# A change to a kernel

A Trainium2 kernel in raw Bass. Each change is traced through the code before it is run; then its result is given, and at the end why.

## The inputs

From the reference program:

~~~python
kernel_name = 'mk_prb_d1_jaxref_r4_ac90a2'
_drawn_inputs = setup_inputs
def setup_inputs(seed: int=0):
    np.random.seed(seed)
    _w = jnp.asarray
    def _L0_attn_setup():
        import jax, jax.numpy as jnp
        import numpy as np
        EMBED_DIM = 256
        NUM_HEADS = 16
        HEAD_DIM = EMBED_DIM // NUM_HEADS
        B, T = (2, 512)
        key = jax.random.key(seed)
        ks = jax.random.split(key, 7)
        s = 0.02
        return {'x': jax.random.normal(ks[0], (B, T, EMBED_DIM), dtype=jnp.float32), 'Wq': jax.random.normal(ks[1], (EMBED_DIM, EMBED_DIM), dtype=jnp.float32) * s, 'bq': jax.random.normal(ks[2], (EMBED_DIM,), dtype=jnp.float32) * s, 'Wkv': jax.random.normal(ks[3], (2 * HEAD_DIM, EMBED_DIM), dtype=jnp.float32) * s, 'bkv': jax.random.normal(ks[4], (2 * HEAD_DIM,), dtype=jnp.float32) * s, 'Wo': jax.random.normal(ks[5], (EMBED_DIM, EMBED_DIM), dtype=jnp.float32) * s, 'bo': jax.random.normal(ks[6], (EMBED_DIM,), dtype=jnp.float32) * s}
    _L0_attn_in = _L0_attn_setup()
    def _L0_ffn_setup():
        import jax, jax.numpy as jnp
        import numpy as np
        from jax import lax
        TOP_K = 1
        key = jax.random.key(seed)
        ks = jax.random.split(key, 9)
        B, N, C = (4, 512, 256)
        E, L, R = (6, 100, 16)
        return {'feats': jax.random.normal(ks[0], (B, N, C), jnp.float32), 'A': jax.random.normal(ks[1], (E, L, R), jnp.float32) * 0.05, 'B': jax.random.normal(ks[2], (E, R, C), jnp.float32) * 0.05, 'w_gate': jax.random.normal(ks[3], (C, E), jnp.float32) * 0.02, 'wt_w': jax.random.normal(ks[4], (C, C), jnp.float32) * (1.0 / np.sqrt(C)), 'wt_b': jax.random.normal(ks[5], (C,), jnp.float32) * 0.01, 'wd_w': jax.random.normal(ks[6], (C, C), jnp.float32) * (1.0 / np.sqrt(C)), 'wd_b': jax.random.normal(ks[7], (C,), jnp.float32) * 0.01, 'scale': jnp.full((1,), 0.001, jnp.float32)}
    _L0_ffn_in = _L0_ffn_setup()
    _d = {'L0_attn_x': _L0_attn_in['x'], 'L0_attn_Wq': _L0_attn_in['Wq'], 'L0_attn_bq': _L0_attn_in['bq'], 'L0_attn_Wkv': _L0_attn_in['Wkv'], 'L0_attn_bkv': _L0_attn_in['bkv'], 'L0_attn_Wo': _L0_attn_in['Wo'], 'L0_attn_bo': _L0_attn_in['bo'], 'L0_ffn_A': _L0_ffn_in['A'], 'L0_ffn_B': _L0_ffn_in['B'], 'L0_ffn_w_gate': _L0_ffn_in['w_gate'], 'L0_ffn_wt_w': _L0_ffn_in['wt_w'], 'L0_ffn_wt_b': _L0_ffn_in['wt_b'], 'L0_ffn_wd_w': _L0_ffn_in['wd_w'], 'L0_ffn_wd_b': _L0_ffn_in['wd_b'], 'L0_ffn_scale': _L0_ffn_in['scale']}
    _x0 = _d['L0_attn_x']
    _d['L0_attn_x'] = jax.random.normal(jax.random.fold_in(jax.random.key(seed), 1), (16, 512, 256), dtype=_x0.dtype)
    del _x0
    return _d
def setup_inputs(seed=0):
    import zlib
    import numpy as np
    out = dict(_drawn_inputs(seed))
    spreads = {}
    factors = {'L0_attn_Wq': 8.0,
     'L0_attn_bq': 8.0,
     'L0_attn_Wkv': 8.0,
     'L0_attn_bkv': 8.0,
     'L0_attn_Wo': 8.0,
     'L0_attn_bo': 5.436,
     'L0_ffn_A': 8.0,
     'L0_ffn_B': 8.0,
     'L0_ffn_w_gate': 8.0,
     'L0_ffn_wt_w': 8.0,
     'L0_ffn_wt_b': 8.0,
     'L0_ffn_wd_w': 8.0,
     'L0_ffn_wd_b': 8.0}
    for name, (base, spread) in spreads.items():
        noise = np.random.default_rng([zlib.crc32(name.encode()), seed]).standard_normal(out[name].shape)
        drawn = base * np.exp(spread * noise) if base else spread * noise
        out[name] = jnp.asarray(drawn.astype(out[name].dtype))
    for name, factor in factors.items():
        out[name] = (out[name] * factor).astype(out[name].dtype)
    return out
~~~

## The kernel

This version passes the check below. Parts that the changes do not touch are left out, as marked.

~~~python
from contextlib import ExitStack
import concourse.bass as bass
from concourse import mybir
F32 = mybir.dt.float32
F16 = mybir.dt.float16
BF16 = mybir.dt.bfloat16
I32 = mybir.dt.int32
ALU = mybir.AluOpType
ACT = mybir.ActivationFunctionType
AX = mybir.AxisListType.X
XY = mybir.AxisListType.XY
NB = 16
T = 512
C = 256
H = 16
D = 16
NE = 6
NL = 100
NR = 16
ER = NE * NR
U0, K0, V0, WC = C, C + ER, C + ER + D, C + ER + D + 32
UKW = ER + D
LN_EPS = 1e-5
F32_EPS = 1.1920928955078125e-07
N1, N2 = 4, 3
PR = 12
LB = 44
LV = 12
NT = 64 * NB
SLOT = {
    "load": -100, "stats0": -80, "stats1": -79, "stats2": -78, "stats3": -77, "aggr": -76, "var": -75.4,
    "root": -74.4, "refine": -73.2, "norm": -70.2, "xt0": -57, "xt1": -56.9, "xte0": -56.4, "xte1": -56.3,
    "residual": -55.2, "uk": -53, "uke": -52.4, "ks": -51.2, "kd": -48.2, "q0": -49, "qe0": -48.4, "qs0": -47.2,
    "qw0": -44.2, "vg": -45, "vge": -44.4, "q1": -41, "qe1": -40.4, "qs1": -39.2, "qw1": -36.2, "qread": -18.2,
    "vt": -37, "vte": -36.4, "gate": -34.2, "mask": -31.2, "mk": -29, "mke": -28.4, "utm": -27.2, "s": -21,
    "smax": -20.4, "sexp": -18.2, "ssum": -16.2, "snorm": -15.2, "p": -9, "pte": -8.4, "a": -5, "mm": -4.4,
    "d0": -1, "dexp0": -0.4, "d1": 3, "dexp1": 3.6, "guard0": 4.8, "dlog0": 10.2, "radd0": 11.8,
    "d2": 47, "dexp2": 47.6, "d3": 51, "dexp3": 51.6, "guard1": 52.8, "dlog1": 58.2, "radd1": 59.8,
    "o0": 159, "fo0": 159.6, "st0": 161.2, "o1": 167, "fo1": 167.6, "st1": 169.2,
}
FIRST = {
    "residual": 2.2, "qread": -35, "p": 1.2, "pte": 1.8, "a": 5.2, "mm": 5.8, "d0": 9.2, "dexp0": 9.8,
    "d1": 13.2, "dexp1": 13.8, "guard0": 14.8, "dlog0": 20.2, "radd0": 21.8,
}
LAST = {
    "o0": 125, "fo0": 125.6, "st0": 127.2, "o1": 126, "fo1": 126.6, "st1": 127.6,
}
SETUP = {
    "rng": -72, "rg": -71, "two": -70.5, "bs": -70, "scl": -69.5, "alpha": -60, "bw0": -34, "bwe0": -33.4,
    "bw1": -33.8, "bwe1": -33.3, "w2": -25, "w2e": -24.4,
}
HALF = {"ms": 1.3, "mt": 3.2, "mte": 3.8, "md": 4.4}
QUARTER = {"ot": 63.3, "ow": 64.2}
PARTH = {"lr": 66.2, "or": 66.3, "rec": 68.8, "lw": 69.4, "rb": 72.2, "on": 75.2}
PE_NAMES = ("ab", "pv", "rg", "bs", "bw0", "bw1", "w2", "xt0", "xt1", "uk", "q0", "q1", "vg", "vt", "mk", "s", "p",
            "a", "d0", "d1", "d2", "d3", "mt", "o0", "o1")
ACT_NAMES = ("root", "alpha", "bwe0", "bwe1", "w2e", "xte0", "xte1", "vge", "vte", "mke", "sexp", "pte", "dexp0",
             "dexp1", "dexp2", "dexp3", "dlog0", "dlog1", "mte", "ex", "ot")
DVE_NAMES = ("rng", "two", "scl", "stats0", "stats1", "stats2", "stats3", "aggr", "var", "refine", "uke", "qe0",
             "qe1", "gate", "smax", "ssum", "mm", "mx", "rec", "fo0", "fo1")
POOL_NAMES = ("refine", "norm", "residual", "ks", "qs0", "qs1", "mask", "utm", "snorm", "guard0", "guard1", "radd0",
              "radd1", "ms", "on")
SP_NAMES = ("load", "kd", "qw0", "qw1", "qread", "md", "ow", "lr", "or", "lw", "rb", "st0", "st1")
def slots():
    at = {}
    def put(name, slot, key):
        at.setdefault(name, {})[round(100 * slot)] = key
    for b in range(NB):
# ... lines 69 to 91 left out
    def __init__(self, e):
        self.e, self.seen = e, {}
    def wait_ge(self, sem, value):
        if value > self.seen.get(id(sem), 0):
            self.seen[id(sem)] = value
            self.e.wait_ge(sem, value)
def build(nc, x, wcat, wqT, woT, wtT, wtb, bq, bkv, bo, wdb, As, Am, scale, out):
    ctx = ExitStack()
    with ctx:
        def sb(name, shape, dt=F32):
            return ctx.enter_context(nc.sbuf_tensor(name, shape, dt))
        def ps(name):
            return ctx.enter_context(nc.psum_tensor(name, [128, 512], F32))
        sems = {}
        def S(name):
            if name not in sems:
                sems[name] = ctx.enter_context(nc.semaphore("s_" + name))
            return sems[name]
        X = sb("X", [128, 2, 4, C])
        XN = sb("XN", [128, 2, 4, C])
        Rs = sb("Rs", [128, 5, 4, C])
# ... lines 113 to 122 left out
        xT = sb("xT", [128, 2, 2, T])
        qf = sb("qf", [128, 2, T])
        Qp = sb("Qp", [128, 2, 2, T], F16)
        Q16 = sb("Q16", [128, 2, H, T // 2], F16)
        UK = sb("UK", [128, T])
        KS = sb("KS", [128, 2, T], F16)
        K16 = sb("K16", [128, 3, T], F16)
        VGs = sb("VGs", [128, 128])
        VK = sb("VK", [128, 3, 4, 32])
        G = sb("G", [128, 4, NE])
        UTm = sb("UTm", [128, T])
        mk = sb("mk", [128, 4, ER], BF16)
# ... lines 135 to 146 left out
        PT = sb("PT", [128, T])
# ... lines 148 to 150 left out
        P = sb("P", [128, PR, T])
        M = sb("M", [128, 2, 2, H])
        Ms = sb("Ms", [128, 2, H])
        M2 = sb("M2", [128, 2, 2, H], F16)
        MT = sb("MT", [64, 2, 128], F16)
# ... lines 156 to 158 left out
        Rb = sb("Rb", [128, T])
        Op = sb("Op", [128, T])
        On = sb("On", [128, 2, 2, T])
        OUT = sb("OUT", [128, 2, 2, C])
        wc = sb("wc", [128, 2, WC])
        wq = sb("wq", [128, 2, C])
        wo = sb("wo", [128, 2, C])
        wt = sb("wt", [128, 2, C])
        BW = sb("BW", [128, 2, ER + 1])
# ... lines 168 to 170 left out
        bq_s = sb("bq_s", [128, 2])
        bk_s = sb("bk_s", [128, D])
        ukb = sb("ukb", [128, 1])
# ... lines 174 to 182 left out
        rng = sb("rng", [128, 2])
        two = sb("two", [1, 2])
        fac = sb("fac", [1, 4])
        one = sb("one", [1, 128])
        scl = sb("scl", [128, 4])
# ... lines 188 to 190 left out
        qd = nc.dram_tensor("q_pieces", (2, 2, H, D, T), F16, kind="Internal").ap()
        od = nc.dram_tensor("o_parts", (2, 2, 8, 2, D, T), F32, kind="Internal").ap()
        ld = nc.dram_tensor("l_parts", (4, 8 * T), F32, kind="Internal").ap()
        def bc(ap, n):
            return ap.unsqueeze(len(ap.shape)).to_broadcast(list(ap.shape) + [n])
        at = slots()
        def due(name, n):
            return at[name].get(n)
        def ticks(*names):
            return sorted({n for name in names for n in at[name]})
        FREED1 = {
            "ab": lambda t: (S("mx"), t + 1), "uk": lambda b: (S("uke"), b + 1), "s": lambda b: (S("sd"), b + 1),
            "q0": lambda b: (S("qe"), 2 * b + 1), "q1": lambda b: (S("qe"), 2 * b + 2),
            "a": lambda b: (S("mm"), b + 1), "rg": lambda b: (S("two"), 1), "bs": lambda b: (S("scl"), 1),
            "o0": lambda b: (S("fo"), 2 * b + 1), "o1": lambda b: (S("fo"), 2 * b + 2),
            "d0": lambda b: (S("cx"), 4 * b + 1), "d1": lambda b: (S("cx"), 4 * b + 2),
            "d2": lambda b: (S("cx"), 4 * b + 3), "d3": lambda b: (S("cx"), 4 * b + 4),
        }
# ... lines 209 to 214 left out
        }
        def turns(freed, first, last):
            return sorted((n, name, key) for name in freed for n, key in at[name].items()
                          if name != "ab" or first <= key < last)
        TURNS = (turns(FREED1, 0, NT), turns(FREED2, LB, NT + LB))
        TURN = tuple({(name, key): k for k, (_, name, key) in enumerate(t)} for t in TURNS)
        def bank1(name, key):
            return R1[TURN[0][name, key] % N1]
        def bank2(name, key):
            return R2[TURN[1][name, key] % N2]
        def before1(name, key):
            k = TURN[0][name, key] - N1
            return FREED1[TURNS[0][k][1]](TURNS[0][k][2]) if k >= 0 else (S("id"), 0)
        def before2(name, key):
            k = TURN[1][name, key] - N2
            return FREED2[TURNS[1][k][1]](TURNS[1][k][2]) if k >= 0 else (S("id"), 0)
        def halves(ap):
            return ap.rearrange("p (i c) -> p i c", i=2)
        block = ctx.enter_context(nc.Block())
        @block.tensor
        def _(e):
            w = Engine(e)
            for n in ticks(*PE_NAMES):
                if (t := due("ab", n)) is not None:
                    u = t - LB
                    if t < NT:
                        b = t // 64
                        if t == 0:
                            w.wait_ge(S("qf"), 96)
                        if t == 16 or t and t % 64 == 0:
                            w.wait_ge(S(f"qr_{b % 2}"), 96 * (b // 2 + 1))
                        if t % 64 == 0:
                            w.wait_ge(S("kd"), 96 * (b + 1))
                        w.wait_ge(*before1("ab", t))
                    if u >= 0:
# ... lines 250 to 295 left out
                if due("w2", n) is not None:
# ... lines 297 to 299 left out
                    for c in range(2):
                        mm = e.matmul(bank2("w2", 0)[0:ER + 1, 0:C], BW[:, c, :], wc[:, c, 0:C],
                                      start=(c == 0), stop=(c == 1))
                    mm.then_inc(S("w2"))
                for c in range(2):
                    if (b := due(f"xt{c}", n)) is not None:
# ... lines 306 to 309 left out
                            mm = e.transpose(bank2(f"xt{c}", b)[:, 128 * i:128 * i + 128],
                                             XN[:, b % 2, i, 128 * c:128 * c + 128], idf[:, :])
                        mm.then_inc(S("xt"))
                if (b := due("uk", n)) is not None:
                    w.wait_ge(*before1("uk", b))
                    w.wait_ge(S("xte"), 2 * b + 2)
                    w.wait_ge(S("wcs"), 1)
                    for c in range(2):
                        mm = e.matmul(bank1("uk", b)[0:UKW, :], wc[:, c, U0:U0 + UKW], xT[:, b % 2, c, :],
                                      start=(c == 0), stop=(c == 1))
                    mm.then_inc(S("uk"))
                for g in range(2):
                    if (b := due(f"q{g}", n)) is not None:
                        w.wait_ge(*before1(f"q{g}", b))
                        w.wait_ge(S("xte"), 2 * b + 2)
                        w.wait_ge(S("wqs"), 1)
                        for c in range(2):
                            mm = e.matmul(bank1(f"q{g}", b)[:, :], wq[:, c, 128 * g:128 * g + 128], xT[:, b % 2, c, :],
                                          start=(c == 0), stop=(c == 1))
                        mm.then_inc(S("q"))
                if (b := due("vg", n)) is not None:
                    w.wait_ge(*before2("vg", b))
                    w.wait_ge(S("xte"), 2 * b + 2)
                    for c in range(2):
                        for i in range(4):
                            mm = e.matmul(bank2("vg", b)[32 * i:32 * i + 32, 0:128], wc[:, c, V0:V0 + 32],
                                          xT[:, b % 2, c, 128 * i:128 * i + 128], start=(c == 0), stop=(c == 1))
                    mm.then_inc(S("vg"))
                if (b := due("vt", n)) is not None:
                    w.wait_ge(*before2("vt", b))
                    w.wait_ge(S("vge"), b + 1)
                    e.transpose(bank2("vt", b)[:, 0:128], VGs[:, :], idf[:, :]).then_inc(S("vt"))
                if (b := due("mk", n)) is not None:
                    w.wait_ge(*before2("mk", b))
                    w.wait_ge(S("mk"), b + 1)
                    o = bank2("mk", b)[:, :].bitcast(BF16)
                    for i in range(4):
# ... lines 347 to 368 left out
                for t in range(4):
                    if (b := due(f"d{t}", n)) is not None:
                        dst = bank1(f"d{t}", b)[:, 0:C]
                        w.wait_ge(*before1(f"d{t}", b))
                        w.wait_ge(S("xte"), 2 * b + 2)
                        w.wait_ge(S("mm"), b + 1)
                        w.wait_ge(S("w2e"), 1)
# ... lines 376 to 381 left out
                if (g := due("mt", n)) is not None:
                    w.wait_ge(*before2("mt", g))
                    w.wait_ge(S("m2"), g + 1)
                    e.transpose(bank2("mt", g)[:, :].bitcast(F16)[0:64, 0:128],
                                M2[:, :, :, :].rearrange("p a k h -> p (a k h)"), idh[:, :]).then_inc(S("mt"))
                for k in range(2):
                    if (b := due(f"o{k}", n)) is not None:
                        dst = bank1(f"o{k}", b)
                        w.wait_ge(*before1(f"o{k}", b))
                        w.wait_ge(S("on"), 2 * b + 2)
                        w.wait_ge(S("wo"), 64)
                        for i in range(2):
                            t = 2 * k + i
                            for part in range(2):
                                mm = e.matmul(dst[:, C * i:C * i + C], On[:, b % 2, part, 128 * t:128 * t + 128],
                                              wo[:, part, :], start=(part == 0), stop=(part == 1))
                        mm.then_inc(S("o"))
        @block.scalar
        def _(e):
            w = Engine(e)
            e.preload_act_table_set("natural_log_exp_and_others")
            alpha = e.alloc_register("alpha")
            for n in ticks(*ACT_NAMES):
# ... lines 405 to 410 left out
                if due("alpha", n) is not None:
                    w.wait_ge(S("scl"), 1)
                    e.reg_load(alpha, scl[0:1, 2:3].bitcast(I32))
                for h in range(2):
# ... lines 415 to 478 left out
        def _(e):
# ... lines 480 to 494 left out
            for n in ticks(*DVE_NAMES):
# ... lines 496 to 512 left out
                    e.tensor_reduce(two[:, :], bank1("rg", 0)[0:1, 0:256].rearrange("p (k n) -> p k n", k=2), AX,
                                    ALU.max).then_inc(S("t0"))
# ... lines 515 to 524 left out
                    e.tensor_scalar(fac[:, 0:2], fac[:, 0:2], 2.0 ** 11, None, ALU.mult).then_inc(S("two"))
                if due("scl", n) is not None:
                    w.wait_ge(S("bs"), 1)
                    e.tensor_copy(scl[:, 0:3], bank1("bs", 0)[:, 0:3]).then_inc(S("scl"))
# ... lines 529 to 547 left out
                if (b := due("var", n)) is not None:
                    w.wait_ge(S("mvd"), b + 1)
                    w.wait_ge(S("ry"), b)
                    e.tensor_scalar(ve[:, :], mv[:, :, 1], LN_EPS, None, ALU.add).then_inc(S("ve"))
                if (b := due("refine", n)) == 0:
                    w.wait_ge(S("y0"), 1)
# ... lines 554 to 556 left out
                    w.wait_ge(S("y3"), 1)
                    e.tensor_scalar(y4[:, :], y3[:, :], -0.5, 1.5, ALU.mult, ALU.add).then_inc(S("y4"))
                    w.wait_ge(S("y4"), 1)
                    e.tensor_tensor(rstd[:, :], y4[:, :], y0[:, :], ALU.mult).then_inc(S("ry"))
                if (b := due("uke", n)) is not None:
                    w.wait_ge(S("uk"), b + 1)
                    w.wait_ge(S("bks"), 1)
                    w.wait_ge(S("utm"), b)
                    w.wait_ge(S("kl"), b)
                    e.tensor_scalar(UK[0:UKW, :], bank1("uk", b)[0:UKW, :], ukb[0:UKW, 0:1], None,
                                    ALU.add).then_inc(S("uke"))
                for g in range(2):
                    if (b := due(f"qe{g}", n)) is not None:
                        w.wait_ge(S("q"), 2 * b + g + 1)
                        w.wait_ge(S("bqs"), 1)
                        w.wait_ge(S("ql"), 2 * (b - 1) + g + 1)
                        e.tensor_scalar(qf[:, g, :], bank1(f"q{g}", b)[:, :], bq_s[:, g:g + 1], None,
                                        ALU.add).then_inc(S("qe"))
                if (b := due("gate", n)) is not None:
                    w.wait_ge(S("gt"), b + 1)
                    e.tensor_reduce(gmx[:, :], G[:, :, :], AX, ALU.max).then_inc(S("g0"))
# ... lines 578 to 585 left out
                    w.wait_ge(S("g3"), b + 1)
                    w.wait_ge(S("mk"), b)
                    e.tensor_tensor(oh[:, :, :], gw[:, :, :], bc(gm2[:, :], NE), ALU.is_equal).then_inc(S("oh"))
                if (b := due("smax", n)) is not None:
# ... lines 590 to 594 left out
                    e.tensor_tensor(Sd[:, :, :], s4, bc(smx[:, :], NL), ALU.subtract).then_inc(S("sd"))
# ... lines 596 to 601 left out
                if (b := due("mm", n)) is not None:
                    w.wait_ge(S("ma"), b + 1)
                    w.wait_ge(S("mke"), b + 1)
                    w.wait_ge(S("ones"), 5)
                    w.wait_ge(S("d"), 4 * b)
                    e.tensor_tensor(MmT[0:ER + 1, :], bank1("a", b)[0:ER + 1, :], mkT[0:ER + 1, :],
                                    ALU.mult).then_inc(S("mm"))
                if (t := due("mx", n)) is not None:
                    w.wait_ge(S("a"), t + 1)
                    w.wait_ge(S("m2"), t // 32 - 1)
                    e.tensor_reduce(M[:, t // 32 % 2, t % 2, t % 32 // 2:t % 32 // 2 + 1], bank1("ab", t)[:, :], AX,
                                    ALU.max, negate=True).then_inc(S("mx"))
                if (nh := due("rec", n)) is not None:
                    w.wait_ge(S("lr"), 16 * (nh + 1))
                    w.wait_ge(S("lw"), 16 * nh)
                    e.reciprocal(Rc[:, :], Lc[:, :]).then_inc(S("rec"))
                for k in range(2):
                    if (b := due(f"fo{k}", n)) is not None:
                        w.wait_ge(S("o"), 2 * b + k + 1)
                        w.wait_ge(S("r2"), 2 * b + k + 1)
                        w.wait_ge(S(f"st_{k}"), 16 * b)
                        e.tensor_tensor(OUT[:, k, :, :], halves(bank1(f"o{k}", b)[:, :]),
                                        Rs[:, b % 5, 2 * k:2 * k + 2, :], ALU.add).then_inc(S("fo"))
        @block.gpsimd
        def _(e):
            w = Engine(e)
# ... lines 628 to 634 left out
            for n in ticks(*POOL_NAMES):
                if (b := due("refine", n)):
# ... lines 637 to 640 left out
                    w.wait_ge(S("y3"), b + 1)
                    e.tensor_scalar(y4[:, :], y3[:, :], -0.5, 1.5, ALU.mult, ALU.add).then_inc(S("y4"))
                    w.wait_ge(S("y4"), b + 1)
                    e.tensor_tensor(rstd[:, :], y4[:, :], y0[:, :], ALU.mult).then_inc(S("ry"))
                if (b := due("norm", n)) is not None:
# ... lines 646 to 651 left out
                    for i in range(4):
                        e.tensor_scalar(XN[:, b % 2, i, :], X[:, b % 2, i, :], nmu[:, i:i + 1], rstd[:, i:i + 1],
                                        ALU.add, ALU.mult).then_inc(S("xn"))
                if (b := due("residual", n)) is not None:
                    w.wait_ge(S("xn"), 4 * b + 4)
                    w.wait_ge(S("fo"), 2 * (b - 4))
                    e.tensor_tensor(Rs[:, b % 5, :, :], X[:, b % 2, :, :], XN[:, b % 2, :, :],
                                    ALU.add).then_inc(S("r0"))
                    w.wait_ge(S("r0"), b + 1)
                    w.wait_ge(S("bo"), 16)
                    e.tensor_tensor(Rs[:, b % 5, :, :], Rs[:, b % 5, :, :],
                                    bo_s[:, :].unsqueeze(1).to_broadcast([128, 4, C]), ALU.add).then_inc(S("r1"))
                if (b := due("ks", n)) is not None:
                    w.wait_ge(S("uke"), b + 1)
                    w.wait_ge(S("kd"), 96 * b)
                    e.tensor_copy(KS[0:UKW, 0, :], UK[0:UKW, :]).then_inc(S("kh"))
                    w.wait_ge(S("kh"), b + 1)
                    e.tensor_tensor(KS[0:UKW, 1, :], UK[0:UKW, :], KS[0:UKW, 0, :], ALU.subtract).then_inc(S("kl"))
                for g in range(2):
                    if (b := due(f"qs{g}", n)) is not None:
                        w.wait_ge(S("qe"), 2 * b + g + 1)
                        w.wait_ge(S(f"qw_{g}"), 16 * b)
                        e.tensor_copy(Qp[:, g, 0, :], qf[:, g, :]).then_inc(S("qh"))
                        w.wait_ge(S("qh"), 2 * b + g + 1)
                        e.tensor_tensor(Qp[:, g, 1, :], qf[:, g, :], Qp[:, g, 0, :], ALU.subtract).then_inc(S("ql"))
                if (b := due("mask", n)) is not None:
                    w.wait_ge(S("oh"), b + 1)
                    w.wait_ge(S("mkt"), b)
                    e.tensor_copy(mk[:, :, :].rearrange("p i (e r) -> p i e r", r=NR),
                                  bc(oh[:, :, :], NR)).then_inc(S("mk"))
                if (b := due("utm", n)) is not None:
                    w.wait_ge(S("mke"), b + 1)
                    w.wait_ge(S("uke"), b + 1)
                    w.wait_ge(S("sc"), b)
                    e.tensor_tensor(UTm[0:ER, :], UK[0:ER, :], mkT[0:ER, :], ALU.mult).then_inc(S("utm"))
                if (g := due("ms", n)) is not None:
                    w.wait_ge(S("mx"), 32 * g + 32)
                    w.wait_ge(S("mt"), g)
                    e.tensor_scalar(Ms[:, :, :], M[:, g % 2, :, :], 2.0 ** -15, None, ALU.mult).then_inc(S("ms"))
                    w.wait_ge(S("ms"), g + 1)
                    e.tensor_copy(M2[:, :, 0, :], Ms[:, :, :]).then_inc(S("m1"))
                    w.wait_ge(S("m1"), g + 1)
                    e.tensor_tensor(M2[:, :, 1, :], Ms[:, :, :], M2[:, :, 0, :], ALU.subtract).then_inc(S("m2"))
                if (b := due("snorm", n)) is not None:
                    w.wait_ge(S("sr"), b + 1)
                    w.wait_ge(S("pt"), b)
                    e.tensor_tensor(En[:, :, :], Es[:, :, :], bc(sR[:, :], NL), ALU.mult).then_inc(S("en"))
                for k in range(2):
                    if (b := due(f"guard{k}", n)) is not None:
# ... lines 701 to 703 left out
                        w.wait_ge(S("c0"), 2 * b + k + 1)
                        e.tensor_tensor(cx, cx, cz, ALU.add).then_inc(S("c1"))
                    if (b := due(f"radd{k}", n)) is not None:
                        w.wait_ge(S("lg"), 2 * b + k + 1)
                        w.wait_ge(S("r1"), b + 1)
                        e.tensor_tensor(Rs[:, b % 5, 2 * k:2 * k + 2, :], Rs[:, b % 5, 2 * k:2 * k + 2, :],
                                        Cz[:, 2 * k:2 * k + 2, :], ALU.add).then_inc(S("r2"))
                if (nh := due("on", n)) is not None:
                    w.wait_ge(S("or"), 16 * (nh + 1))
                    w.wait_ge(S("rb"), 16 * (nh + 1))
                    w.wait_ge(S("o"), 2 * (nh // 2 - 1))
                    e.tensor_tensor(On[:, nh // 2 % 2, nh % 2, :].rearrange("p (t h) -> p h t", h=H),
                                    Op[:, :].rearrange("p (h t) -> p h t", h=H),
                                    Rb[:, :].rearrange("p (h t) -> p h t", h=H), ALU.mult).then_inc(S("on"))
        @block.sync
        def _(e):
            w = Engine(e)
            e.dma_start(X[:, 0, :, :], x[0].rearrange("(i p) c -> p i c", p=128)).then_inc(S("x_0"), 16)
            e.dma_start(wq[:, :, :], wqT.rearrange("(c p) n -> p c n", p=128)).then_inc(S("wq"), 16)
            e.dma_start(wc[:, :, :], wcat.rearrange("(c p) n -> p c n", p=128)).then_inc(S("wc"), 16)
            e.dma_start(bq_s[:, :], bq.rearrange("(c p) -> p c", p=128),
                        allow_slow_non_contiguous=True).then_inc(S("bq"), 16)
# ... lines 726 to 744 left out
            for n in ticks(*SP_NAMES):
# ... lines 746 to 750 left out
                if (b := due("kd", n)) is not None:
                    w.wait_ge(S("kl"), b + 1)
                    w.wait_ge(S("kc"), 2)
                    w.wait_ge(S("b"), 64 * (b - 2))
                    for k, piece in enumerate((0, 0, 1)):
                        for a in range(2):
                            p = 64 * a + 16 * k
                            e.dma_start(K16[p:p + 16, b % 3, :], KS[96:112, piece, :]).then_inc(S("kd"), 16)
                for g in range(2):
                    if (b := due(f"qw{g}", n)) is not None:
                        w.wait_ge(S("ql"), 2 * b + g + 1)
                        w.wait_ge(S(f"qr_{b % 2}"), 96 * (b // 2))
                        e.dma_start(qd[b % 2, :, 8 * g:8 * g + 8].rearrange("p h d t -> (h d) p t"),
                                    Qp[:, g, :, :]).then_inc(S(f"qw_{g}"), 16)
                if (b := due("qread", n)) is not None:
                    if b >= 2:
                        w.wait_ge(S("b"), 64 * (b - 1))
                    for h0, h1, sem in ((0, 8, "qf"), (8, H, "qr_0")) if b == 0 else ((0, H, f"qr_{b % 2}"),):
# ... lines 769 to 797 left out
                if (nh := due("or", n)) is not None:
                    w.wait_ge(S("on"), nh)
                    e.dma_start(Op[:, :], od[nh // 2 % 2, nh % 2, :, 0]).then_inc(S("or"), 16)
                if (nh := due("lw", n)) is not None:
                    w.wait_ge(S("rec"), nh + 1)
                    w.wait_ge(S("rb"), 16 * (nh - 3))
                    e.dma_start(ld[nh % 4].rearrange("(p n) -> p n", n=32), Rc[:, :]).then_inc(S("lw"), 16)
                if (nh := due("rb", n)) is not None:
                    w.wait_ge(S("lw"), 16 * (nh + 1))
                    w.wait_ge(S("on"), nh)
                    e.dma_start(Rb[:, :], ld[nh % 4].rearrange("(j t) -> j t", t=T).unsqueeze(1)
                                .to_broadcast([8, D, T])).then_inc(S("rb"), 16)
                for k in range(2):
                    if (b := due(f"st{k}", n)) is not None:
                        w.wait_ge(S("fo"), 2 * b + k + 1)
                        e.dma_start(out[b, 256 * k:256 * k + 256, :].rearrange("(i p) c -> p i c", p=128),
                                    OUT[:, k, :, :]).then_inc(S(f"st_{k}"), 16)
            for k in range(2):
                w.wait_ge(S(f"st_{k}"), 16 * NB)
                w.wait_ge(S(f"qr_{k}"), 96 * (NB // 2))
                w.wait_ge(S(f"ow_{k}"), 16 * 2 * NB)
def kernel(**inputs):
# ... lines 820 to 842 left out
    for name, v in arrays.items():
        v = np.ascontiguousarray(v)
        feed[f"in_{name}"] = v
        args.append(nc.dram_tensor(f"in_{name}", v.shape, mybir.dt.from_np(v.dtype), kind="ExternalInput").ap())
    o = nc.dram_tensor("out_0", (NB, T, C), F32, kind="ExternalOutput").ap()
# ... lines 848 to 851 left out
~~~

## The check

Each version is built for the chip and then run in the instruction-level simulator with its race detector on. The run must end, and the outputs must be finite and agree with the reference within bounds. A version can fail by a data race, a semaphore race, a deadlock, NaN or inf, wrong values, a read of memory that it has not written, or a refusal by the build. The simulator fills memory that was never written with NaN and refuses most reads of bytes that still belong to an earlier tile.

## Change 1, to the kernel above

~~~diff
--- before.py
+++ after.py
@@ -28,36 +28,41 @@
 LV = 12
 NT = 64 * NB
 SLOT = {
-    "load": -100, "stats0": -80, "stats1": -79, "stats2": -78, "stats3": -77, "aggr": -76, "var": -75.4,
-    "root": -74.4, "refine": -73.2, "norm": -70.2, "xt0": -57, "xt1": -56.9, "xte0": -56.4, "xte1": -56.3,
-    "residual": -55.2, "uk": -53, "uke": -52.4, "ks": -51.2, "kd": -48.2, "q0": -49, "qe0": -48.4, "qs0": -47.2,
-    "qw0": -44.2, "vg": -45, "vge": -44.4, "q1": -41, "qe1": -40.4, "qs1": -39.2, "qw1": -36.2, "qread": -18.2,
-    "vt": -37, "vte": -36.4, "gate": -34.2, "mask": -31.2, "mk": -29, "mke": -28.4, "utm": -27.2, "s": -21,
-    "smax": -20.4, "sexp": -18.2, "ssum": -16.2, "snorm": -15.2, "p": -9, "pte": -8.4, "a": -5, "mm": -4.4,
-    "d0": -1, "dexp0": -0.4, "d1": 3, "dexp1": 3.6, "guard0": 4.8, "dlog0": 10.2, "radd0": 11.8,
-    "d2": 47, "dexp2": 47.6, "d3": 51, "dexp3": 51.6, "guard1": 52.8, "dlog1": 58.2, "radd1": 59.8,
-    "o0": 159, "fo0": 159.6, "st0": 161.2, "o1": 167, "fo1": 167.6, "st1": 169.2,
+    "load": -116, "stats0": -97, "stats1": -96, "stats2": -95, "stats3": -94, "aggr": -93, "var": -92.4,
+    "root": -91.4, "refine": -90.2, "norm": -87.2, "xt0": -73.1, "xte0": -72.4, "xt1": -69.1, "xte1": -68.4,
+    "residual": -67.2, "q00": -57, "qe00": -56.4, "q01": -53, "qe01": -52.4, "qs0": -51.2, "qw0": -48.2,
+    "uk0": -49, "uke0": -48.4, "vg": -48.9, "vge": -48.3, "uk1": -45, "uke1": -44.4, "ks": -43.2, "kd": -40.2,
+    "q10": -41, "qe10": -40.4, "vt": -40.9, "vte": -40.3, "q11": -37, "qe11": -36.4, "qs1": -35.2, "qw1": -32.2,
+    "qread": -18.2, "gate": -38.2, "mask": -34.2, "mk": -28.9, "mke": -28.3, "utm": -27.2, "s": -21,
+    "smax": -20.4, "sexp": -18.8, "ssum": -17.4, "snorm": -16.2, "p": -12.9, "pte": -12.3, "a": -5, "mm": -4.4,
+    "d0": -1, "dexp0": -0.4, "d1": 7, "dexp1": 7.6, "guard0": 8.8, "dlog0": 13.2, "radd0": 14.8,
+    "d2": 39, "dexp2": 39.6, "d3": 47, "dexp3": 47.6, "guard1": 48.8, "dlog1": 53.2, "radd1": 54.8,
+    "o0": 131, "fo0": 131.6, "o1": 163, "fo1": 163.6, "st0": 165.2, "o2": 179, "fo2": 179.6, "o3": 183,
+    "fo3": 183.6, "st1": 185.2,
 }
 FIRST = {
-    "residual": 2.2, "qread": -35, "p": 1.2, "pte": 1.8, "a": 5.2, "mm": 5.8, "d0": 9.2, "dexp0": 9.8,
+    "residual": -42, "q10": -52, "qe10": -51.4, "q11": -51, "qe11": -50.4, "qs1": -49.2, "qw1": -46.2,
+    "qread": -38, "p": 1.2, "pte": 1.8, "a": 5.2, "mm": 5.8, "d0": 9.2, "dexp0": 9.8,
     "d1": 13.2, "dexp1": 13.8, "guard0": 14.8, "dlog0": 20.2, "radd0": 21.8,
 }
 LAST = {
-    "o0": 125, "fo0": 125.6, "st0": 127.2, "o1": 126, "fo1": 126.6, "st1": 127.6,
+    "o0": 125, "fo0": 125.6, "o1": 126, "fo1": 126.6, "st0": 127, "o2": 127.2, "fo2": 127.8, "o3": 128.2,
+    "fo3": 128.8, "st1": 129,
 }
 SETUP = {
-    "rng": -72, "rg": -71, "two": -70.5, "bs": -70, "scl": -69.5, "alpha": -60, "bw0": -34, "bwe0": -33.4,
+    "rng": -88, "rg": -87, "two": -86.5, "bs": -86, "scl": -85.5, "alpha": -60, "bw0": -34, "bwe0": -33.4,
     "bw1": -33.8, "bwe1": -33.3, "w2": -25, "w2e": -24.4,
 }
 HALF = {"ms": 1.3, "mt": 3.2, "mte": 3.8, "md": 4.4}
 QUARTER = {"ot": 63.3, "ow": 64.2}
 PARTH = {"lr": 66.2, "or": 66.3, "rec": 68.8, "lw": 69.4, "rb": 72.2, "on": 75.2}
-PE_NAMES = ("ab", "pv", "rg", "bs", "bw0", "bw1", "w2", "xt0", "xt1", "uk", "q0", "q1", "vg", "vt", "mk", "s", "p",
-            "a", "d0", "d1", "d2", "d3", "mt", "o0", "o1")
+PE_NAMES = ("ab", "pv", "rg", "bs", "bw0", "bw1", "w2", "xt0", "xt1", "uk0", "uk1", "q00", "q01", "q10",
+            "q11", "vg", "vt", "mk", "s", "p", "a", "d0", "d1", "d2", "d3", "mt", "o0", "o1", "o2", "o3")
 ACT_NAMES = ("root", "alpha", "bwe0", "bwe1", "w2e", "xte0", "xte1", "vge", "vte", "mke", "sexp", "pte", "dexp0",
              "dexp1", "dexp2", "dexp3", "dlog0", "dlog1", "mte", "ex", "ot")
-DVE_NAMES = ("rng", "two", "scl", "stats0", "stats1", "stats2", "stats3", "aggr", "var", "refine", "uke", "qe0",
-             "qe1", "gate", "smax", "ssum", "mm", "mx", "rec", "fo0", "fo1")
+DVE_NAMES = ("rng", "two", "scl", "stats0", "stats1", "stats2", "stats3", "aggr", "var", "refine", "uke0",
+             "uke1", "qe00", "qe01", "qe10", "qe11", "gate", "smax", "ssum", "mm", "mx", "rec", "fo0", "fo1", "fo2",
+             "fo3")
 POOL_NAMES = ("refine", "norm", "residual", "ks", "qs0", "qs1", "mask", "utm", "snorm", "guard0", "guard1", "radd0",
               "radd1", "ms", "on")
 SP_NAMES = ("load", "kd", "qw0", "qw1", "qread", "md", "ow", "lr", "or", "lw", "rb", "st0", "st1")
@@ -159,7 +164,7 @@
         Rb = sb("Rb", [128, T])
         Op = sb("Op", [128, T])
         On = sb("On", [128, 2, 2, T])
-        OUT = sb("OUT", [128, 2, 2, C])
+        OUT = sb("OUT", [128, 4, C])
         wc = sb("wc", [128, 2, WC])
         wq = sb("wq", [128, 2, C])
         wo = sb("wo", [128, 2, C])
@@ -199,10 +204,13 @@
         def ticks(*names):
             return sorted({n for name in names for n in at[name]})
         FREED1 = {
-            "ab": lambda t: (S("mx"), t + 1), "uk": lambda b: (S("uke"), b + 1), "s": lambda b: (S("sd"), b + 1),
-            "q0": lambda b: (S("qe"), 2 * b + 1), "q1": lambda b: (S("qe"), 2 * b + 2),
+            "ab": lambda t: (S("mx"), t + 1), "s": lambda b: (S("sd"), b + 1),
+            "uk0": lambda b: (S("uke"), 2 * b + 1), "uk1": lambda b: (S("uke"), 2 * b + 2),
+            "q00": lambda b: (S("qe0"), 2 * b + 1), "q01": lambda b: (S("qe0"), 2 * b + 2),
+            "q10": lambda b: (S("qe1"), 2 * b + 1), "q11": lambda b: (S("qe1"), 2 * b + 2),
             "a": lambda b: (S("mm"), b + 1), "rg": lambda b: (S("two"), 1), "bs": lambda b: (S("scl"), 1),
-            "o0": lambda b: (S("fo"), 2 * b + 1), "o1": lambda b: (S("fo"), 2 * b + 2),
+            "o0": lambda b: (S("fo"), 4 * b + 1), "o1": lambda b: (S("fo"), 4 * b + 2),
+            "o2": lambda b: (S("fo"), 4 * b + 3), "o3": lambda b: (S("fo"), 4 * b + 4),
             "d0": lambda b: (S("cx"), 4 * b + 1), "d1": lambda b: (S("cx"), 4 * b + 2),
             "d2": lambda b: (S("cx"), 4 * b + 3), "d3": lambda b: (S("cx"), 4 * b + 4),
         }
@@ -228,8 +236,6 @@
         def before2(name, key):
             k = TURN[1][name, key] - N2
             return FREED2[TURNS[1][k][1]](TURNS[1][k][2]) if k >= 0 else (S("id"), 0)
-        def halves(ap):
-            return ap.rearrange("p (i c) -> p i c", i=2)
         block = ctx.enter_context(nc.Block())
         @block.tensor
         def _(e):
@@ -310,23 +316,24 @@
                             mm = e.transpose(bank2(f"xt{c}", b)[:, 128 * i:128 * i + 128],
                                              XN[:, b % 2, i, 128 * c:128 * c + 128], idf[:, :])
                         mm.then_inc(S("xt"))
-                if (b := due("uk", n)) is not None:
-                    w.wait_ge(*before1("uk", b))
-                    w.wait_ge(S("xte"), 2 * b + 2)
-                    w.wait_ge(S("wcs"), 1)
-                    for c in range(2):
-                        mm = e.matmul(bank1("uk", b)[0:UKW, :], wc[:, c, U0:U0 + UKW], xT[:, b % 2, c, :],
-                                      start=(c == 0), stop=(c == 1))
-                    mm.then_inc(S("uk"))
-                for g in range(2):
-                    if (b := due(f"q{g}", n)) is not None:
-                        w.wait_ge(*before1(f"q{g}", b))
+                for k in range(2):
+                    if (b := due(f"uk{k}", n)) is not None:
+                        w.wait_ge(*before1(f"uk{k}", b))
+                        w.wait_ge(S("xte"), 2 * b + 2)
+                        w.wait_ge(S("wcs"), 1)
+                        for c in range(2):
+                            mm = e.matmul(bank1(f"uk{k}", b)[0:UKW, 0:C], wc[:, c, U0:U0 + UKW],
+                                          xT[:, b % 2, c, C * k:C * k + C], start=(c == 0), stop=(c == 1))
+                        mm.then_inc(S("uk"))
+                for g, k in ((0, 0), (0, 1), (1, 0), (1, 1)):
+                    if (b := due(f"q{g}{k}", n)) is not None:
+                        w.wait_ge(*before1(f"q{g}{k}", b))
                         w.wait_ge(S("xte"), 2 * b + 2)
                         w.wait_ge(S("wqs"), 1)
                         for c in range(2):
-                            mm = e.matmul(bank1(f"q{g}", b)[:, :], wq[:, c, 128 * g:128 * g + 128], xT[:, b % 2, c, :],
-                                          start=(c == 0), stop=(c == 1))
-                        mm.then_inc(S("q"))
+                            mm = e.matmul(bank1(f"q{g}{k}", b)[:, 0:C], wq[:, c, 128 * g:128 * g + 128],
+                                          xT[:, b % 2, c, C * k:C * k + C], start=(c == 0), stop=(c == 1))
+                        mm.then_inc(S(f"q{g}"))
                 if (b := due("vg", n)) is not None:
                     w.wait_ge(*before2("vg", b))
                     w.wait_ge(S("xte"), 2 * b + 2)
@@ -384,17 +391,14 @@
                     w.wait_ge(S("m2"), g + 1)
                     e.transpose(bank2("mt", g)[:, :].bitcast(F16)[0:64, 0:128],
                                 M2[:, :, :, :].rearrange("p a k h -> p (a k h)"), idh[:, :]).then_inc(S("mt"))
-                for k in range(2):
-                    if (b := due(f"o{k}", n)) is not None:
-                        dst = bank1(f"o{k}", b)
-                        w.wait_ge(*before1(f"o{k}", b))
+                for t in range(4):
+                    if (b := due(f"o{t}", n)) is not None:
+                        w.wait_ge(*before1(f"o{t}", b))
                         w.wait_ge(S("on"), 2 * b + 2)
                         w.wait_ge(S("wo"), 64)
-                        for i in range(2):
-                            t = 2 * k + i
-                            for part in range(2):
-                                mm = e.matmul(dst[:, C * i:C * i + C], On[:, b % 2, part, 128 * t:128 * t + 128],
-                                              wo[:, part, :], start=(part == 0), stop=(part == 1))
+                        for part in range(2):
+                            mm = e.matmul(bank1(f"o{t}", b)[:, 0:C], On[:, b % 2, part, 128 * t:128 * t + 128],
+                                          wo[:, part, :], start=(part == 0), stop=(part == 1))
                         mm.then_inc(S("o"))
         @block.scalar
         def _(e):
@@ -558,20 +562,21 @@
                     e.tensor_scalar(y4[:, :], y3[:, :], -0.5, 1.5, ALU.mult, ALU.add).then_inc(S("y4"))
                     w.wait_ge(S("y4"), 1)
                     e.tensor_tensor(rstd[:, :], y4[:, :], y0[:, :], ALU.mult).then_inc(S("ry"))
-                if (b := due("uke", n)) is not None:
-                    w.wait_ge(S("uk"), b + 1)
-                    w.wait_ge(S("bks"), 1)
-                    w.wait_ge(S("utm"), b)
-                    w.wait_ge(S("kl"), b)
-                    e.tensor_scalar(UK[0:UKW, :], bank1("uk", b)[0:UKW, :], ukb[0:UKW, 0:1], None,
-                                    ALU.add).then_inc(S("uke"))
-                for g in range(2):
-                    if (b := due(f"qe{g}", n)) is not None:
-                        w.wait_ge(S("q"), 2 * b + g + 1)
+                for k in range(2):
+                    if (b := due(f"uke{k}", n)) is not None:
+                        w.wait_ge(S("uk"), 2 * b + k + 1)
+                        w.wait_ge(S("bks"), 1)
+                        w.wait_ge(S("utm"), b)
+                        w.wait_ge(S("kl"), b)
+                        e.tensor_scalar(UK[0:UKW, C * k:C * k + C], bank1(f"uk{k}", b)[0:UKW, 0:C], ukb[0:UKW, 0:1],
+                                        None, ALU.add).then_inc(S("uke"))
+                for g, k in ((0, 0), (0, 1), (1, 0), (1, 1)):
+                    if (b := due(f"qe{g}{k}", n)) is not None:
+                        w.wait_ge(S(f"q{g}"), 2 * b + k + 1)
                         w.wait_ge(S("bqs"), 1)
-                        w.wait_ge(S("ql"), 2 * (b - 1) + g + 1)
-                        e.tensor_scalar(qf[:, g, :], bank1(f"q{g}", b)[:, :], bq_s[:, g:g + 1], None,
-                                        ALU.add).then_inc(S("qe"))
+                        w.wait_ge(S(f"ql{g}"), b)
+                        e.tensor_scalar(qf[:, g, C * k:C * k + C], bank1(f"q{g}{k}", b)[:, 0:C], bq_s[:, g:g + 1],
+                                        None, ALU.add).then_inc(S(f"qe{g}"))
                 if (b := due("gate", n)) is not None:
                     w.wait_ge(S("gt"), b + 1)
                     e.tensor_reduce(gmx[:, :], G[:, :, :], AX, ALU.max).then_inc(S("g0"))
@@ -615,13 +620,13 @@
                     w.wait_ge(S("lr"), 16 * (nh + 1))
                     w.wait_ge(S("lw"), 16 * nh)
                     e.reciprocal(Rc[:, :], Lc[:, :]).then_inc(S("rec"))
-                for k in range(2):
-                    if (b := due(f"fo{k}", n)) is not None:
-                        w.wait_ge(S("o"), 2 * b + k + 1)
-                        w.wait_ge(S("r2"), 2 * b + k + 1)
-                        w.wait_ge(S(f"st_{k}"), 16 * b)
-                        e.tensor_tensor(OUT[:, k, :, :], halves(bank1(f"o{k}", b)[:, :]),
-                                        Rs[:, b % 5, 2 * k:2 * k + 2, :], ALU.add).then_inc(S("fo"))
+                for t in range(4):
+                    if (b := due(f"fo{t}", n)) is not None:
+                        w.wait_ge(S("o"), 4 * b + t + 1)
+                        w.wait_ge(S("r2"), 2 * b + t // 2 + 1)
+                        w.wait_ge(S(f"st_{t // 2}"), 16 * b)
+                        e.tensor_tensor(OUT[:, t, :], bank1(f"o{t}", b)[:, 0:C], Rs[:, b % 5, t, :],
+                                        ALU.add).then_inc(S("fo"))
         @block.gpsimd
         def _(e):
             w = Engine(e)
@@ -654,7 +659,7 @@
                                         ALU.add, ALU.mult).then_inc(S("xn"))
                 if (b := due("residual", n)) is not None:
                     w.wait_ge(S("xn"), 4 * b + 4)
-                    w.wait_ge(S("fo"), 2 * (b - 4))
+                    w.wait_ge(S("fo"), 4 * (b - 4))
                     e.tensor_tensor(Rs[:, b % 5, :, :], X[:, b % 2, :, :], XN[:, b % 2, :, :],
                                     ALU.add).then_inc(S("r0"))
                     w.wait_ge(S("r0"), b + 1)
@@ -662,18 +667,19 @@
                     e.tensor_tensor(Rs[:, b % 5, :, :], Rs[:, b % 5, :, :],
                                     bo_s[:, :].unsqueeze(1).to_broadcast([128, 4, C]), ALU.add).then_inc(S("r1"))
                 if (b := due("ks", n)) is not None:
-                    w.wait_ge(S("uke"), b + 1)
+                    w.wait_ge(S("uke"), 2 * b + 2)
                     w.wait_ge(S("kd"), 96 * b)
                     e.tensor_copy(KS[0:UKW, 0, :], UK[0:UKW, :]).then_inc(S("kh"))
                     w.wait_ge(S("kh"), b + 1)
                     e.tensor_tensor(KS[0:UKW, 1, :], UK[0:UKW, :], KS[0:UKW, 0, :], ALU.subtract).then_inc(S("kl"))
                 for g in range(2):
                     if (b := due(f"qs{g}", n)) is not None:
-                        w.wait_ge(S("qe"), 2 * b + g + 1)
+                        w.wait_ge(S(f"qe{g}"), 2 * b + 2)
                         w.wait_ge(S(f"qw_{g}"), 16 * b)
-                        e.tensor_copy(Qp[:, g, 0, :], qf[:, g, :]).then_inc(S("qh"))
-                        w.wait_ge(S("qh"), 2 * b + g + 1)
-                        e.tensor_tensor(Qp[:, g, 1, :], qf[:, g, :], Qp[:, g, 0, :], ALU.subtract).then_inc(S("ql"))
+                        e.tensor_copy(Qp[:, g, 0, :], qf[:, g, :]).then_inc(S(f"qh{g}"))
+                        w.wait_ge(S(f"qh{g}"), b + 1)
+                        e.tensor_tensor(Qp[:, g, 1, :], qf[:, g, :], Qp[:, g, 0, :],
+                                        ALU.subtract).then_inc(S(f"ql{g}"))
                 if (b := due("mask", n)) is not None:
                     w.wait_ge(S("oh"), b + 1)
                     w.wait_ge(S("mkt"), b)
@@ -681,7 +687,7 @@
                                   bc(oh[:, :, :], NR)).then_inc(S("mk"))
                 if (b := due("utm", n)) is not None:
                     w.wait_ge(S("mke"), b + 1)
-                    w.wait_ge(S("uke"), b + 1)
+                    w.wait_ge(S("uke"), 2 * b + 2)
                     w.wait_ge(S("sc"), b)
                     e.tensor_tensor(UTm[0:ER, :], UK[0:ER, :], mkT[0:ER, :], ALU.mult).then_inc(S("utm"))
                 if (g := due("ms", n)) is not None:
@@ -711,7 +717,7 @@
                 if (nh := due("on", n)) is not None:
                     w.wait_ge(S("or"), 16 * (nh + 1))
                     w.wait_ge(S("rb"), 16 * (nh + 1))
-                    w.wait_ge(S("o"), 2 * (nh // 2 - 1))
+                    w.wait_ge(S("o"), 4 * (nh // 2 - 1))
                     e.tensor_tensor(On[:, nh // 2 % 2, nh % 2, :].rearrange("p (t h) -> p h t", h=H),
                                     Op[:, :].rearrange("p (h t) -> p h t", h=H),
                                     Rb[:, :].rearrange("p (h t) -> p h t", h=H), ALU.mult).then_inc(S("on"))
@@ -758,7 +764,7 @@
                             e.dma_start(K16[p:p + 16, b % 3, :], KS[96:112, piece, :]).then_inc(S("kd"), 16)
                 for g in range(2):
                     if (b := due(f"qw{g}", n)) is not None:
-                        w.wait_ge(S("ql"), 2 * b + g + 1)
+                        w.wait_ge(S(f"ql{g}"), b + 1)
                         w.wait_ge(S(f"qr_{b % 2}"), 96 * (b // 2))
                         e.dma_start(qd[b % 2, :, 8 * g:8 * g + 8].rearrange("p h d t -> (h d) p t"),
                                     Qp[:, g, :, :]).then_inc(S(f"qw_{g}"), 16)
@@ -809,9 +815,9 @@
                                 .to_broadcast([8, D, T])).then_inc(S("rb"), 16)
                 for k in range(2):
                     if (b := due(f"st{k}", n)) is not None:
-                        w.wait_ge(S("fo"), 2 * b + k + 1)
+                        w.wait_ge(S("fo"), 4 * b + 2 * k + 2)
                         e.dma_start(out[b, 256 * k:256 * k + 256, :].rearrange("(i p) c -> p i c", p=128),
-                                    OUT[:, k, :, :]).then_inc(S(f"st_{k}"), 16)
+                                    OUT[:, 2 * k:2 * k + 2, :]).then_inc(S(f"st_{k}"), 16)
             for k in range(2):
                 w.wait_ge(S(f"st_{k}"), 16 * NB)
                 w.wait_ge(S(f"qr_{k}"), 96 * (NB // 2))
~~~

### Trace

1. Hunks, in order.
 - Tables: new ticks throughout; `uk`, `q0`, `q1`, `o0`, `o1` become two `uk`, four `q`, four `o`; FIRST, LAST, SETUP and the name tuples follow.
 - `OUT` becomes [128, 4, C].
 - `FREED1`: new keys and counts. `halves` is deleted.
 - PE: `uk{k}`, `q{g}{k}`, `o{t}` each fill 256 columns of a rotating bank.
 - DVE: `uke{k}`, `qe{g}{k}`, `fo{t}`.
 - Pool: `residual`, `ks`, `qs`, `utm`, `on` counts. SP: `qw`, `st`.
 - Semaphores: `q`, `qe`, `qh`, `ql` split by g; `uke`, `uk`, `o`, `fo` counts double.
 Lines 69 to 91 of `slots` are left out, so the base added to HALF, QUARTER and PARTH is unknown; a stride of 64 slots per b is assumed from `NT = 64 * NB`.

2. Shapes. `uk{k}`: output [112, 256], rhs `xT[:, b % 2, c, C*k:C*k+C]` with C=256, so k=1 covers 256..511 of T=512. The two halves fill `UK[0:112, 0:512]`. `q{g}{k}` fills `qf[:, g, 0:512]` alike. `o{t}` uses `On[..., 128t:128t+128]`, t=0..3, and writes 256 fp32 columns, 1 KiB, inside one 2 KiB bank. The groups are c or part = 0, 1 with start on the first. Each group has its own rotating bank, so the zero-region clearing that the Trainium skill's PSUM page describes touches no live neighbour as long as rotation holds. DVE reads one PSUM input and SBUF scalars or one SBUF tensor, which is legal. `OUT` keeps 4 KiB per partition.

3. Semaphore counts for q. PE issues q00 then q01 for each b, so `q0` reaches 2b+1, 2b+2; `qe00` and `qe01` wait for those and raise `qe0` equally. `qs0` waits `qe0 >= 2b+2`, then `qh0 >= b+1`, raises `ql0` to b+1; `qw0` waits that. Overwriting `qf` waits `ql{g} >= b`, the previous batch's last reader. At b=0: 0. At b=15: `qe1` 32, `ql1` 16. Would FIRST, which moves q10 to -52 and q11 to -51, disturb an order? g=0 and g=1 have separate counters, and q00 (-57), q01 (-53) precede; none is mixed.

4. Counts for uk. `uk` and `uke` reach 2b+1, 2b+2. `ks` and `utm` both wait `uke >= 2b+2`, so both halves are written. `uke0` and `uke1` wait `utm >= b` and `kl >= b`, both readers of the old `UK`. At b=7: utm 7, kl 7, `uke` 15 and 16. Closed by these waits. FREED1 for uk0 uses 2b+1, matching DVE order.

5. Counts for the output. `o` and `fo` reach 4b+t+1. `st0` waits 4b+2, `st1` 4b+4, matching `OUT[:, 2*k:2*k+2]`. `fo{t}` waits `st_{t//2} >= 16*b`, so tiles 0 and 1 wait for the first store of b-1, and 2 and 3 for the second. `r2 >= 2b + t//2 + 1` matches `radd0`, `radd1`. `residual` waits `fo >= 4(b-4)`: at b=5 that is 4, all of batch 0, the user of `Rs[:, 0]`. `on` waits `o >= 4(nh//2 - 1)`: at nh=4, 4, so batch 0's four matmul groups have read `On[:, 0]`. All correct. Order across batches: o3(14) is at 896+183=1079 and o0(15) at 960+125=1085, so no inversion; fo3(14) 1079.6 precedes fo0(15) 1085.6.

6. Bank rotation with tied ticks. Residues mod 64: q00 7, q01 11, uk0 15, uk1 19, q10 23, q11 27, d2 39, s 43, d3 47, a 59, d0 63, o 3, 35, 51, 55. d1(b) at 64b+7 ties with q00(b+1). Sorted turns: ab = k, d1 = k+1, q00 = k+2; PE issues ab, q00, d1. Does the swap break a bank? q00 waits turn k-2, d1 waits turn k-3, and their banks differ. The next user of d1's bank is turn k+5, issued after d1 and waiting on `cx`. Neither waits on the other. Closes through `before1`.

7. First trips. rg, bs, q00, q01, q10 are turns 0..4: q10 waits `two >= 1`, raised by DVE at -86.5. Then q11 waits scl, uk0 waits `qe0 >= 1`, uk1 waits `qe0 >= 2`. On DVE qe00 -56.4, qe01 -52.4, qe10 -51.4, qe11 -50.4, uke0 -48.4: same order as PE. No cycle.

8. PE now waits for `on >= 2b+2` at 64b+131 instead of 64b+159. Could PE stop before feeding DVE's rec? The chain is on, rb, lw, rec, lr, and DVE must pass its mx before rec, each needing an ab. The PARTH base is not shown, but the passing code's LAST had fo0 at 960+125.6 on DVE, needing on(31) and hence rec(31) before it. Under the stride of 64, rec(2b+1) lies below 64b+125.6, so it needs mx only up to about 125, and PE has issued ab through 131. Similarly rb on SP had to lie no later than 64b+127.2, before st0. Pool's on is 3 slots after rb, at most near 64b+130.2; its predecessors need work PE has issued by then. fo0 at 131.6 follows rec. No cycle found.

9. LAST: st0 moves from 127.2 to 127. SP must issue rb(31) before st0, or it waits for a `fo` that needs rb. The old value bounds rb at 127.2 or below; rb strictly after 127 but not after 127.2 would deadlock. That needs a base of about 55 for the last part, and the line is left out. This stays an open narrow window. Within the tail, fo1 126.6, st0 127, o2 127.2, fo2 127.8, o3 128.2, st1 129 are consistent per engine: o2 needs only bank turns already freed by fo or mx, and st1 follows st0.

10. Moved prep stages. load(b) at -116 comes after residual(b-2) at -195.2. xte0(b) at 64b-72.4 comes after d3(b-2) at 64b-81, so reuse of `xT` cannot cycle if the left-out wait asks for no `d` later than d3(b-2). FIRST residual(0) at -42 precedes load(2) at 12 and norm(2) at 40.8. ks -43.2 follows uke1 -44.4; kd -40.2 follows. qw1(0) -46.2 precedes qread(0) -38; later qw1 -32.2 precedes qread -18.2. DVE's gate at -38.2 follows vte -40.3. p -12.9, pte -12.3, a -5 keep order.

11. The old names. Any left-out line still waiting on plain `ql`, `qe`, `qh` or `q` would never be satisfied. The printed producers and consumers of the q path are all renamed, and the left-out lines are not guessed at. Four more semaphores look harmless.

12. Weighing. Counts, shapes and bank turns agree on every printed line. The riskiest change is the earlier wait of `o0` for `on`, which the old LAST positions bound; the riskiest new write is the half `UK` evacuation, closed by `utm >= b`, `kl >= b` and `uke >= 2b+2`. The residual doubt is a deadlock at st0 in the tail. A pass is the forecast.

Verdict before the run: it passes the check (chance of passing: 85 in 100).

### Result

The version passed the check.

## Why change 1 passed

A near version deadlocked:

~~~text
DeadlockException: Deadlock detected!
simulate(): machine quiescent with 45 timeline(s) still parked — deadlock:
  core 0 I-10115: parked on SemWait { wait: SyncWait { sync_type: semaphore, id: 122, ant_name: Some("s_gt"), wait_mode: sem_ge_imm, wait_value: Some(2), wait_reg: None }, receive_overhead_ns: 7 }
  core 0 I-13267: parked on SemWait { wait: SyncWait { sync_type: semaphore, id: 214, ant_name: Some("s_r0"), wait_mode: sem_ge_imm, wait_value: Some(2), wait_reg: None }, receive_overhead_ns: 8 }
[cut]
~~~

From that version to this one:

~~~diff
--- before.py
+++ after.py
@@ -42,5 +42,5 @@
 }
 FIRST = {
-    "residual": 2.2, "q10": -52, "qe10": -51.4, "q11": -51, "qe11": -50.4, "qs1": -49.2, "qw1": -46.2,
+    "residual": -42, "q10": -52, "qe10": -51.4, "q11": -51, "qe11": -50.4, "qs1": -49.2, "qw1": -46.2,
     "qread": -38, "p": 1.2, "pte": 1.8, "a": 5.2, "mm": 5.8, "d0": 9.2, "dexp0": 9.8,
     "d1": 13.2, "dexp1": 13.8, "guard0": 14.8, "dlog0": 20.2, "radd0": 21.8,
~~~

The easiest place to break is the special slot of `residual` for batch 0. This change moves `"residual": -55.2` to -67.2, so with 64 slots per batch `residual` for b=1 stands at 64 - 67.2 = -3.2. The Pool engine issues in slot order, and `w.wait_ge(S("r0"), b + 1)` counts batches. Batch 0 must therefore be issued before -3.2. `"residual": -42` in `FIRST` does that: `r0` reaches 1 in batch 0 and 2 in batch 1.

The near version kept 2.2. Pool then meets batch 1 first. Its first add raises `r0` to 1, and its wait asks for 2, which only batch 0's add, later on the same queue, could give. I-13267, parked on `s_r0` at `wait_value: Some(2)`, is this wait. I-10115, parked on `s_gt` at 2, is likely a follower: Pool never issues batch 0's `guard0` at 14.8, so ACT likely stalls at `dlog0`, 20.2, before batch 1's `vte` at 23.7. The producer of `gt` is not printed.

In the kernel before the change, batch 1 stood at 64 - 55.2 = 8.8, so 2.2 was early enough. The rule comes from the code and the message.

On a chip. No chip run of this version is shown, and a pass in the simulator leaves that open.

The trace in hindsight. The forecast was right. Step 10 came nearest: it tested `residual` for batch 0 at -42, but only against `load` at 12 and `norm` at 40.8. The comparison that decides, with `residual` for b=1 at -3.2 on the same Pool queue, was not made, so this risk stayed unclosed. Steps 3 to 7 closed the split counts and bank turns soundly.



Steps 8 and 9 rested on the assumed stride and the unprinted base of `PARTH`; step 11 rested on left-out lines. The pass settles the doubts for the checker: no deadlock at `st0` in the tail, none from the earlier `o0`, and no unmet wait left on an old name.

To carry over. When a slot table moves a stage earlier but batch 0 has its own slot, compare batch 0's slot with batch 1's new slot on the same in-order queue. A wait counting `b + 1` on that queue's own semaphore deadlocks if batch 1 comes first.
